# Runtime loops on all five engines replaced by Python unrolling, with the section tables and the marker increments after waits removed

A Trainium2 kernel in raw Bass, reviewed for correctness before it was run.

## The reference

~~~python
import numpy as np
import jax
import jax.numpy as jnp
def _softmax(x, axis=-1):
    return jax.nn.softmax(x, axis=axis)
def _gelu(x):
    return jax.nn.gelu(x, approximate=True)
def _silu(x):
    return jax.nn.silu(x)
def _sigmoid(x):
    return jax.nn.sigmoid(x)
def _layernorm(x, axis=-1, eps=1e-5):
    m = jnp.mean(x, axis=axis, keepdims=True)
    v = jnp.var(x, axis=axis, keepdims=True)
    return (x - m) / jnp.sqrt(v + eps)
def _scatter_add(tgt, idx, src, axis=0):
    return tgt.at[idx].add(src)
def _segment_sum(src, seg, n):
    return jax.ops.segment_sum(src, seg, n)
kernel_name = 'mk_adj_preln_d2_adj_256_b3ee7e'
def setup_inputs(seed: int = 0):
    np.random.seed(seed)
    _w = jnp.asarray
    def _rec_inputs():
        import jax
        import jax.numpy as jnp
        _gk = jax.random.key(seed)
        x = -0.0005146 + 1 * jax.random.normal(jax.random.fold_in(_gk, 1), (8, 2048, 256), jnp.float32)
        _a = jax.random.bernoulli(jax.random.fold_in(_gk, 2), 0.015625, (8, 2048, 2048))
        _a = jnp.logical_or(_a, jnp.swapaxes(_a, -1, -2))
        _a = jnp.logical_or(_a, jnp.eye(2048, dtype=bool))
        adj = _a.astype(jnp.int32)
        return x, adj
    x, adj = _rec_inputs()
    def _L0_gnn_setup():
        import jax, jax.numpy as jnp
        import numpy as np
        B, N, C, OUT, S = (4, 2048, 256, 256, 25)
        DENSITY = 0.008
        key = jax.random.key(seed)
        kA, kX, kW = jax.random.split(key, 3)
        A = jax.random.bernoulli(kA, DENSITY, (B, N, N)).astype(jnp.int32)
        X = jax.random.normal(kX, (B, N, C), dtype=jnp.float32)
        W = jax.random.normal(kW, (2 * C, OUT), dtype=jnp.float32) * np.float32(1.0 / np.sqrt(2 * C))
        b = jnp.zeros((OUT,), dtype=jnp.float32)
        return {'A': A, 'X': X, 'W': W, 'b': b}
    _L0_gnn_all = _L0_gnn_setup()
    _L0_gnn_in = {k: v for k, v in _L0_gnn_all.items() if k in ('W', 'b', )}
    del _L0_gnn_all
    def _L1_gnn_setup():
        import jax, jax.numpy as jnp
        import numpy as np
        B, N, F_IN, F_OUT = (8, 2048, 256, 256)
        key = jax.random.key(seed)
        k1, k2, k3, k4 = jax.random.split(key, 4)
        inp = jax.random.normal(k1, (B, N, F_IN), dtype=jnp.float32)
        adj = jax.random.randint(k2, (B, N, N), 0, 2, dtype=jnp.int32)
        W = jax.random.normal(k3, (F_IN, F_OUT), dtype=jnp.float32) * (1.414 * (6.0 / (F_IN + F_OUT)) ** 0.5)
        a = jax.random.normal(k4, (2 * F_OUT, 1), dtype=jnp.float32) * (1.414 * (6.0 / (2 * F_OUT + 1)) ** 0.5)
        return {'inp': inp, 'adj': adj, 'W': W, 'a': a}
    _L1_gnn_all = _L1_gnn_setup()
    _L1_gnn_in = {k: v for k, v in _L1_gnn_all.items() if k in ('W', 'a', )}
    del _L1_gnn_all
    return {
        "x": x,
        "adj": adj,
        "L0_gnn_W": _L0_gnn_in["W"],
        "L0_gnn_b": _L0_gnn_in["b"],
        "L1_gnn_W": _L1_gnn_in["W"],
        "L1_gnn_a": _L1_gnn_in["a"],
    }
def reference(x, adj, L0_gnn_W, L0_gnn_b, L1_gnn_W, L1_gnn_a):
    import jax
    import jax.numpy as jnp
    def _L0_gnn_ref(A, X, W, b):
        import jax, jax.numpy as jnp
        import numpy as np
        B, N, C, OUT, S = (4, 2048, 256, 256, 25)
        DENSITY = 0.008
        mask = A != 0
        neg_inf = jnp.float32(-jnp.inf)
        pri = -jnp.arange(N, dtype=jnp.float32)
        scores = jnp.where(mask, pri, neg_inf)
        vals, idx = jax.lax.top_k(scores, S)
        valid = vals > neg_inf
        feats = jax.vmap(lambda x, i: x[i])(X, idx)
        feats = jnp.where(valid[..., None], feats, neg_inf)
        agg = feats.max(axis=2)
        degree = mask.sum(axis=-1)
        agg = jnp.where((degree <= S)[..., None], jnp.maximum(agg, 0.0), agg)
        h = jnp.concatenate([X, agg], axis=-1)
        out = jax.nn.relu(jnp.einsum('bnf,fo->bno', h, W) + b)
        return out
    def _L1_gnn_ref(inp, adj, W, a):
        import jax, jax.numpy as jnp
        import numpy as np
        B, N, F_IN, F_OUT = (8, 2048, 256, 256)
        h = jnp.einsum('bnf,fo->bno', inp, W)
        a1 = a[:F_OUT, 0]
        a2 = a[F_OUT:, 0]
        s1 = h @ a1
        s2 = h @ a2
        e = jax.nn.leaky_relu(s1[:, :, None] + s2[:, None, :], negative_slope=0.4)
        att = jnp.where(adj > 0, e, jnp.float32(-1e+20))
        att = jax.nn.softmax(att, axis=1)
        h_prime = jnp.einsum('bij,bjo->bio', att, h)
        return jax.nn.gelu(h_prime, approximate=False)
    h = jnp.maximum(_layernorm(x, axis=-1), 0.0)
    x = x + _L0_gnn_ref(adj, h, L0_gnn_W, L0_gnn_b)
    h = jnp.maximum(_layernorm(x, axis=-1), 0.0)
    x = x + _L1_gnn_ref(h, adj, L1_gnn_W, L1_gnn_a)
    return x
_drawn_inputs = setup_inputs
def setup_inputs(seed=0):
    import zlib
    import numpy as np
    out = dict(_drawn_inputs(seed))
    spreads = {'L0_gnn_b': (0.0, 0.1)}
    factors = {}
    for name, (base, spread) in spreads.items():
        noise = np.random.default_rng([zlib.crc32(name.encode()), seed]).standard_normal(out[name].shape)
        drawn = base * np.exp(spread * noise) if base else spread * noise
        out[name] = jnp.asarray(drawn.astype(out[name].dtype))
    for name, factor in factors.items():
        out[name] = (out[name] * factor).astype(out[name].dtype)
    return out
~~~

## The kernel before

This version passed the check below.

Parts that the change does not touch are left out, as marked.

~~~python
from contextlib import ExitStack
import concourse.bass as bass
from concourse import mybir
fp32 = mybir.dt.float32
bf16 = mybir.dt.bfloat16
i32 = mybir.dt.int32
u8 = mybir.dt.uint8
ALU = mybir.AluOpType
ACT = mybir.ActivationFunctionType
AX = mybir.AxisListType
P = 128
NB, N, C = 8, 2048, 256
TILES = N // P
HALF = N // 2
KEEP = 25
ROWS = N + 1
WORD = 8
WORDS = N // WORD
CHUNKS = (13, 12)
PAIRS = TILES // 2
N_FIRST = 6
EPS = 1e-5
EXP_AND_LN = 6
SLOPE = 0.4
BLOCKED = 1e30
C_ID, C_IOTA = 0, P
C_PACK = C_IOTA + WORD
C_ONE = C_PACK + 16
C_KEY = C_ONE + P
C_COLS = C_KEY + WORDS
# ... lines 31 to 37 left out
def graph_layers(nc, x, adj, W0, b0, W1, a1, const_f, const_i, out):
    ctx = ExitStack()
    with ctx:
        def sb(name, shape, dt):
            return ctx.enter_context(nc.sbuf_tensor(name, shape, dt))
        def ps(name, shape, dt):
            return ctx.enter_context(nc.psum_tensor(name, shape, dt))
        def sem(name):
            return ctx.enter_context(nc.semaphore(name))
        table = [nc.dram_tensor(f"h_table{u}", (ROWS, C), fp32).ap() for u in range(2)]
        edges_t = nc.dram_tensor("edges_t", (NB * N, N), u8).ap()
        x1_dram = nc.dram_tensor("x1_rows", (NB * N, C), fp32).ap()
# ... lines 50 to 118 left out
        S = {n: sem(n) for n in (
            "consts_in", "weights_in", "bf16_ready", "weights_ready", "ones_ready", "zeros_ready", "zrow_stored",
            "signed", "signs_transposed", "bits_ready", "edges_ready", "edges_stored", "words_done", "words_scaled", "words_read",
            "idx_ready", "stats_ready", "ln_ready", "rs0_ready", "norm_ready", "hn_ready",
            "agg_ready", "cat_transposed", "cat_ready", "out0_done", "y1_ready", "y1_transposed", "h1t_ready",
            "h_done", "h_saved", "h_copied", "s_copied",
            "blocked_ready", "val_ready", "relu_ready", "leaky_ready", "exp_ready", "hz_ready", "av_done",
            "sweep_done", "gelu_done", "xo_in", "res_ready", "out_stored", "order",
            "sp_passed", "pool_passed", "dve_passed")}
        adj_in = [sem(f"adj_in{u}") for u in range(2)]
        first_in = [sem(f"first_in{m}") for m in range(PAIRS)]
        xn_in = [sem(f"xn_in{u}") for u in range(2)]
        hn_stored = [sem(f"hn_stored{u}") for u in range(2)]
        l_in = [sem(f"l_in{u}") for u in range(2)]
        x1_stored = [sem(f"x1_stored{u}") for u in range(2)]
        edge_in = [sem(f"edge_in{u}") for u in range(2)]
        gathered = [sem(f"gathered{c}") for c in range(len(CHUNKS))]
        maxed = [sem(f"maxed{c}") for c in range(len(CHUNKS))]
        def blocked_of(jj, drain):
            return gb[0][:, 8:12, :].rearrange("p k c -> p (k c)").bitcast(bf16) if drain and jj else nbt
        def lk_of(jj, u, drain):
            return gb[jj][:, 0:8, :].rearrange("p k c -> p (k c)") if drain and u == 0 else lk[jj]
        SECTIONS = {False: [(0, 0, 1), (2, 1, 3), (6, 3, 4), (8, 4, 5), (10, 5, 7), (14, 7, 8)],
                    True: [(0, 0, 1), (2, 1, 4), (8, 4, 5), (10, 5, 6), (12, 6, 7), (14, 7, 8)]}
        def wait_apart(engine, name, semaphore, value):
            engine.wait_ge(semaphore, value)
            engine.sem_inc(S[name], 1)
        def first_rows(m):
            return h_all[:, 2 * m:2 * m + 2, 0:C]
        block = ctx.enter_context(nc.Block())
        @block.sync
        def _(sp):
            def load_adj(a, u):
                sp.dma_start(ad[u][:, :], adj_rows[bass.ds(a * P, P), :]).then_inc(adj_in[u], 16)
            def load_xn(m, dst, loaded):
                sp.dma_start(dst, x_rows[bass.ds(m * 2 * P, 2 * P), :].rearrange("(k p) c -> p k c", p=P)
                             ).then_inc(loaded, 16)
            def store_hn(tb, k, m, u, src):
                wait_apart(sp, "sp_passed", S["hn_ready"], m + 1)
                sp.dma_start(table[tb][k * 2 * P:(k + 1) * 2 * P, :].rearrange("(k p) c -> p k c", p=P), src
                             ).then_inc(hn_stored[u], 16)
            def load_l(tb, b, t, u):
                sp.dma_start(xl[u][:, :], x_rows[bass.ds(b * N + t * P, P), :]).then_inc(l_in[u], 16)
                sp.dma_start(hl[u][:, 0, :], table[tb][t * P:(t + 1) * P, :]).then_inc(l_in[u], 16)
            def load_edge(bt_, t, u):
                sp.dma_start(edge[u][:, :, :], edges_t[bass.ds(bt_ * N + (t % 8) * 2 * P, 2 * P), :]
                             .rearrange("(k p) n -> p k n", p=P)).then_inc(edge_in[u], 16)
# ... lines 166 to 171 left out
            load_adj(1, 1)
            sp.dma_start(w0[:, :, :], W0.rearrange("(k p) o -> p k o", p=P)).then_inc(S["weights_in"], 16)
            sp.dma_start(w1[:, :, 0:C], W1.rearrange("(k p) o -> p k o", p=P)).then_inc(S["weights_in"], 16)
            sp.dma_start(bias0[:, :], b0.rearrange("(a o) -> a o", a=1)).then_inc(S["weights_in"], 16)
            sp.dma_start(val[0][:, 0:2 * C], a1.rearrange("f a -> a f").to_broadcast([P, 2 * C])).then_inc(S["weights_in"], 16)
            sp.sem_inc(S["edges_stored"], 16)
            wait_apart(sp, "sp_passed", S["ones_ready"], 1)
            for tb in range(2):
                sp.dma_start(table[tb][N:ROWS, :], zrow[:, :]).then_inc(S["zrow_stored"], 16)
            for m in range(PAIRS):
                store_hn(0, m, m, m % 2, first_rows(m))
            for a in range(4):
                wait_apart(sp, "sp_passed", S["signed"], a + 1)
                load_adj(2 + a, a % 2)
            for u in range(2):
                wait_apart(sp, "sp_passed", hn_stored[u], 16 * PAIRS // 2)
            load_l(0, 0, 0, 0)
            def store_edges(b, q):
                g4 = b * 4 + q
                wait_apart(sp, "sp_passed", S["edges_ready"], g4 * 4 + 4)
                wait_apart(sp, "sp_passed", S["edges_stored"], g4 * 16 + 16)
                at = 4 * P * (q % 2)
                sp.dma_start(edges_t.rearrange("(b m p) n -> b p m n", p=P, m=TILES)[bass.ds(b, 1)]
                             .rearrange("b p m n -> p (b m) n")[:, :, q * 4 * P:(q + 1) * 4 * P],
                             stage[:, :, at:at + 4 * P]).then_inc(S["edges_stored"], 16)
            store_edges(0, 0)
            def step(b, tb, t, n, a, l, e, w, last):
                v = b * TILES + t
                u = t % 2
                if n:
                    m = (b + 1) * PAIRS + t - N_FIRST
                    wait_apart(sp, "sp_passed", hn_stored[u], (b + 1) * 64 + (t - N_FIRST) // 2 * 16)
                    load_xn(m, xn[u][:, :, :], xn_in[u])
                if e:
                    nt = (t + 1) % 16
                    eb = b - 1 + (t + 1) // 16
                    if t == 15:
                        wait_apart(sp, "sp_passed", S["edges_stored"], 16 * 4 * eb + 16 * 5)
                    if w:
                        wait_apart(sp, "sp_passed", S["blocked_ready"], (b - 1) * 32 + 2 * t)
                    load_edge(eb, nt, nt % 2)
                if l and not (type(b) is int and b == NB - 1 and t == 15):
                    wait_apart(sp, "sp_passed", S["cat_transposed"], v)
                    wait_apart(sp, "sp_passed", S["stats_ready"], PAIRS + v)
                    if t == 15:
                        for k in range(2):
                            wait_apart(sp, "sp_passed", hn_stored[k], b * 64 + 128)
                        load_l(1 - tb, b + 1, 0, 0)
                    else:
                        load_l(tb, b, t + 1, (t + 1) % 2)
                if a:
                    wait_apart(sp, "sp_passed", S["signed"], v + 5)
                    load_adj(v + 6, u)
                if l:
                    wait_apart(sp, "sp_passed", S["stats_ready"], PAIRS + v + 1)
                    sp.dma_start(x1_dram[bass.ds(v * P, P), :], x1[u][:, :]).then_inc(x1_stored[u], 16)
                if n:
                    if t == N_FIRST:
                        wait_apart(sp, "sp_passed", maxed[1], b * TILES + 1)
                        wait_apart(sp, "sp_passed", S["cat_transposed"], b * TILES)
                    store_hn(1 - tb, t - N_FIRST, m, u, xn[u][:, :, :])
                if t % 4 == 3 and l and not (last and t == 15):
                    store_edges(b + (t + 1) // 16, (t + 1) // 4 % 4)
            def load_xo(bt_, h, f):
                wait_apart(sp, "sp_passed", S["res_ready"], f)
                for u in range(2):
                    wait_apart(sp, "sp_passed", x1_stored[u], bt_ * 128 + 128)
                sp.dma_start(xo[:, :, :], x1_dram[bass.ds(bt_ * N + h * HALF, HALF), :]
                             .rearrange("(k p) c -> p k c", p=P)).then_inc(S["xo_in"], 16)
            def store_out(bt_, h, f):
                wait_apart(sp, "sp_passed", S["res_ready"], f + 1)
                sp.dma_start(out_rows[bass.ds(bt_ * N + h * HALF, HALF), :].rearrange("(k p) c -> p k c", p=P),
                             go[:, :, :]).then_inc(S["out_stored"], 16)
            def round_(b, tb, first=False, last=False, drain=False):
                for t in range(TILES):
                    step(b, tb, t, n=0 <= t - N_FIRST < PAIRS and not last and not drain, a=not drain and not (last and t >= 10),
                         l=not drain, e=(not first or t == 15) and not (drain and t == 15),
                         w=not first and not (type(b) is int and b == 1 and t == 0), last=last)
                    if not first:
                        if t == 1 and not (type(b) is int and b == 1):
                            store_out(b - 2, 1, b * 2 - 3)
                        if t == 4:
                            load_xo(b - 1, 0, b * 2 - 2)
                        if t == 9:
                            store_out(b - 1, 0, b * 2 - 2)
                        if t == 12:
                            load_xo(b - 1, 1, b * 2 - 1)
            round_(0, 0, first=True)
            round_(1, 1)
            with sp.Fori(2, NB - 2, 2) as b:
                round_(b, 0)
                round_(b + 1, 1)
            round_(NB - 2, 0)
            round_(NB - 1, 1, last=True)
            round_(NB, 0, drain=True)
            store_out(NB - 1, 1, 2 * NB - 1)
            wait_apart(sp, "sp_passed", S["out_stored"], 16 * 2 * NB)
        @block.gpsimd
        def _(pool):
            nc.gpsimd.memset(zeros[:, :], 0.0).then_inc(S["zeros_ready"], 1)
            pool.wait_ge(S["zrow_stored"], 32)
            with pool.Fori(0, NB, 2) as b2:
                for tb in range(2):
                    b = b2 + tb
                    for u in range(2):
                        wait_apart(pool, "pool_passed", hn_stored[u], b * 64 + 64)
                    with pool.Fori(0, PAIRS) as i:
                        for u in range(2):
                            g = b * TILES + i * 2 + u
                            wait_apart(pool, "pool_passed", S["idx_ready"], g + 1)
                            k = 0
                            for c, n in enumerate(CHUNKS):
                                wait_apart(pool, "pool_passed", maxed[c], g + 1)
                                for s in range(n):
                                    pool.indirect_dma_start(gb[c][:, s + (c > 0), :], None, table[tb],
                                                            bass.IndirectOffsetOnAxis(idx[u][:, k:k + 1], 0)
                                                            ).then_inc(gathered[c], 16)
                                    k += 1
        @block.scalar
        def _(act):
            def sign(k, a, u):
                act.wait_ge(adj_in[u], k * 16 + 16)
                act.wait_ge(S["words_done"], a)
                nc.scalar.activation(sg[:, :], ad[u][:, :], ACT.Sign).then_inc(S["signed"], 1)
            def evacuate_signs(a, col):
                act.wait_ge(S["signs_transposed"], a + 1)
                nc.scalar.activation(bits, sgt.rearrange("p (m n) -> p m n", n=P), ACT.Square).then_inc(S["bits_ready"], 1)
                act.wait_ge(S["edges_stored"], a // 4 * 16)
                nc.scalar.activation(stage[:, :, bass.ds(col, P)], sgt.rearrange("p (m n) -> p m n", n=P), ACT.Relu
                                     ).then_inc(S["edges_ready"], 1)
            def scale_words(a):
                act.wait_ge(S["words_done"], a + 1)
                nc.scalar.activation(wb[:, :], words, ACT.Identity, scale=float(1 << 20)).then_inc(S["words_scaled"], 1)
            def root(q, u, cols):
                act.wait_ge(S["stats_ready"], q + 1)
                nc.scalar.activation(lnv[u][:, cols], mv[u][:, cols, 1], ACT.Ln, bias=EPS).then_inc(S["ln_ready"], 1)
                act.wait_ge(S["ln_ready"], q + 1)
                nc.scalar.activation(rs0[u][:, cols], lnv[u][:, cols], ACT.Exp, scale=-0.5).then_inc(S["rs0_ready"], 1)
            def norm_pair(q, u, rows):
                act.wait_ge(S["norm_ready"], q + 1)
                for k in range(2):
                    ins = nc.scalar.activation(rows[:, k, :], rows[:, k, :], ACT.Relu,
                                               bias=nmr[u][:, k:k + 1], scale=rs[u][:, k:k + 1])
                ins.then_inc(S["hn_ready"], 1)
            def load_tables():
                act.add_instruction(mybir.InstLoadActFuncSet(
# ... lines 318 to 325 left out
            for m in range(PAIRS):
                u = m % 2
                act.wait_ge(first_in[m], 16)
                root(m, u, slice(0, 2))
                norm_pair(m, u, first_rows(m))
            for a in range(1, 4):
                first_masks(a)
            def blocked(i, k, jj, u, cols, drain):
                act.wait_ge(edge_in[u], k * 16 + 16)
                act.wait_ge(S["val_ready"], i - drain)
                nc.scalar.activation(blocked_of(jj, drain)[:, cols], edge[u][:, jj, cols], ACT.Identity, scale=BLOCKED, bias=-BLOCKED
# ... lines 337 to 357 left out
            def step(b, i, u, t, n, a, l, new, old, fl, drain):
# ... lines 359 to 374 left out
                if l:
                    act.wait_ge(S["cat_transposed"], v + 1)
                    nc.scalar.copy(hcat[:, :, :], ps_t[:, :].rearrange("p (k n) -> p k n", n=P)).then_inc(S["cat_ready"], 1)
                if fl is not None:
# ... lines 379 to 387 left out
                if l:
                    act.wait_ge(S["norm_ready"], PAIRS + v + 1)
                    nc.scalar.activation(y1[:, :], x1[u][:, :], ACT.Relu, bias=nmr[u][:, 2:3], scale=rs[u][:, 2:3]
                                         ).then_inc(S["y1_ready"], 1)
                if old and not (drain and new):
                    exp_part(it - 1, j1, 1, before, 1 - u, drain)
                if l:
                    act.wait_ge(S["y1_transposed"], v + 1)
                    nc.scalar.copy(h1t[:, :, :], ps_t[:, 0:C].rearrange("p (k n) -> p k n", n=P)
                                   ).then_inc(S["h1t_ready"], 1)
                if new:
                    if not t:
                        act.wait_ge(S["s_copied"], b)
                    relu_part(it, j, 0, sweep, u, drain)
                if old and drain and new:
                    exp_part(it - 1, j1, 1, before, 1 - u, drain)
                if t == 0 and new:
                    act.wait_ge(S["h_saved"], b * TILES)
                    act.wait_ge(S["hz_ready"], (b - 1) * 32)
                    nc.scalar.copy(h_all[:, :, :], h_acc[:, :, :]).then_inc(S["h_copied"], 1)
                if l:
                    act.wait_ge(S["h_done"], v + 1)
                    if not (type(b) is int and b == 0):
                        act.wait_ge(S["s_copied"], b)
                        act.wait_ge(S["h_copied"], b)
                    nc.scalar.copy(h_acc[:, bass.ds(i * 2 + u, 1), :].rearrange("p a c -> p (a c)"), ps_l[:, 0:C + 1])
                    nc.scalar.copy(s1_acc[:, bass.ds((i * 2 + u) * P, P)], ps_l[:, 384:384 + P]).then_inc(S["h_saved"], 1)
                if a:
                    scale_words(v + 4)
                if n:
                    norm_pair(PAIRS + v, u, xn[u])
            def round_(b, first=False, last=False, drain=False):
                def pair(i, t0):
                    for u in range(2):
                        t = t0 + u
                        one = type(b) is int and b == 1
                        fl = {1: b * 2 - 3, 9: b * 2 - 2}.get(t) if not first and not (one and t == 1) else None
                        step(b, i, u, t, n=0 <= t - N_FIRST < PAIRS and not last and not drain, a=not drain and not (last and t >= 12),
                             l=not drain, new=not first, old=not first and not (one and t == 0), fl=fl, drain=drain)
                for t0, i0, end in SECTIONS[last]:
                    if end == i0 + 1:
                        pair(i0, t0)
                    else:
                        with act.Fori(i0, end) as i:
                            pair(i, t0)
            round_(0, first=True)
            round_(1)
            with act.Fori(2, NB - 1) as b:
                round_(b)
            round_(NB - 1, last=True)
            round_(NB, drain=True)
            step(NB + 1, 0, 0, 0, n=False, a=False, l=False, new=False, old=True, fl=None, drain=True)
            flush(2 * NB - 1)
        @block.vector
        def _(dve):
            order = S["order"]
            V = nc.vector
            def end_order(o):
                dve.wait_ge(order, o.n)
                dve.sem_clear(order)
            def statistics(o, src, slot, u, ready=None):
                n = o.mark(V.bn_stats(bn6[:, slot, :], src))
                dve.wait_ge(order, n)
# ... lines 451 to 470 left out
            def read_words(o, a):
                dve.wait_ge(S["words_scaled"], a + 1)
                V.tensor_tensor(wv[:, :], keyed, wb[:, :], ALU.min).then_inc(S["words_read"], 1)
            def search(o, a, u, find_words, find_nodes):
                nodes = cand[:, :, :].rearrange("p k w -> p (k w)")
                work = cand2[:, :, :].rearrange("p k w -> p (k w)")
                nw = nn = o.n
                if find_words:
                    wait_apart(dve, "dve_passed", S["words_read"], a + 1)
                if find_nodes:
                    dve.wait_ge(order, nn)
                    nn = o.mark(V.tensor_tensor(cand2[:, :, :], hi[:, :].unsqueeze(2).to_broadcast([P, KEEP, WORD]),
                                                cf[:, C_IOTA:C_IOTA + WORD].unsqueeze(1).to_broadcast([P, KEEP, WORD]),
                                                ALU.subtract))
                if find_words:
# ... lines 486 to 518 left out
                if find_nodes:
                    dve.wait_ge(order, nn)
                    V.tensor_scalar(idx[u][:, :], top2[:, 0:KEEP], -1.0, float(N), ALU.mult, ALU.add
                                    ).then_inc(S["idx_ready"], 1)
            def chunk_max(o, c, g, u=0):
                dve.wait_ge(gathered[c], (g + 1) * (16 * CHUNKS[c]))
                if c > 0:
                    dve.wait_ge(maxed[c - 1], g + 2)
                dst = gb[1][:, 0, :] if c == 0 else hl[u][:, 1, :]
                if c:
                    dve.wait_ge(S["cat_transposed"], g)
                V.tensor_reduce(dst, gb[c][:, :, :].rearrange("p k c -> p c k"), AX.X, ALU.max).then_inc(maxed[c], 1)
            o = Order(order)
            V.memset(zrow[:, :], 0.0)
            V.memset(ones[:, :], 1.0).then_inc(S["ones_ready"], 1)
            for c in range(len(CHUNKS)):
                dve.sem_inc(maxed[c], 1)
            dve.wait_ge(S["consts_in"], 16 * 3)
            V.tensor_copy(cb[:, :], val[1][:, 0:C_COLS]).then_inc(S["bf16_ready"], 1)
            for m in range(PAIRS):
                u = m % 2
                dve.wait_ge(first_in[m], 16)
                if m >= 2:
                    dve.wait_ge(S["hn_ready"], m - 1)
                dve.wait_ge(order, o.n)
                statistics(o, first_rows(m)[:, 0, :], 0, u)
# ... lines 545 to 566 left out
            read_words(o, 2)
            search(o, 2, 1, True, True)
            chunk_max(o, 0, 0)
            end_order(o)
            def item_value(o, i, j, jj, sweep, drain):
                off = blocked_of(jj, drain)
                if not (type(i) is int and i < 2):
                    wait_apart(dve, "dve_passed", S["leaky_ready"], i - 1)
                wait_apart(dve, "dve_passed", S["blocked_ready"], i + 1)
                if sweep:
                    V.tensor_tensor(val[jj][:, 0:HALF], off[:, HALF:N], s1_all[:, HALF:N], ALU.add
                                    ).then_inc(S["val_ready"], 1)
                    return
                dve.wait_ge(order, o.n)
                V.tensor_tensor_reduce(out=val[jj][:, :], in0=off[:, :], in1=s1_all[:, :], scale=1.0, scalar=-3e38,
# ... lines 582 to 591 left out
            def item_leaky(o, i, jj, sweep, u, drain):
                w, q = HALF if sweep else N, lk_of(jj, u, drain)
                dve.wait_ge(S["relu_ready"], i + 1)
                V.scalar_tensor_tensor(out=q[:, 0:w], in0=val[jj][:, 0:w], scalar=SLOPE, in1=q[:, 0:w],
                                       op0=ALU.mult, op1=ALU.add).then_inc(S["leaky_ready"], 1)
            def item_rows(o, i, j, jj, sweep):
                if sweep == 0:
# ... lines 599 to 602 left out
                V.tensor_scalar(hz[jj][:, :], h_all[:, bass.ds(j, 1), 0:C].rearrange("p a c -> p (a c)"),
                                rz[:, bass.ds(j, 1)], None, ALU.mult).then_inc(S["hz_ready"], 1)
            def flush(o, f):
                dve.wait_ge(S["gelu_done"], f + 1)
                dve.wait_ge(S["xo_in"], f * 16 + 16)
                dve.wait_ge(order, o.n)
                V.tensor_tensor(go[:, :, :], go[:, :, :], xo[:, :, :], ALU.add).then_inc(S["res_ready"], 1)
            def take_s1(o, b):
                dve.wait_ge(S["h_saved"], b * TILES)
                if not (type(b) is int and b == 1):
                    dve.wait_ge(S["val_ready"], (b - 1) * 32)
                o.mark(V.tensor_copy(s1_all[:, :], s1_acc[:, :]))
            def take_s2(o, b):
                o.mark(V.tensor_scalar(s2p[:, :], h_acc[:, :, C], 1 - SLOPE, None, ALU.mult))
                V.tensor_scalar(s2n[:, :], h_acc[:, :, C], SLOPE - 1, None, ALU.mult).then_inc(S["s_copied"], 1)
            def step(o, b, i, u, t, n, words, nodes, l, g, new, old, fl, drain):
                v = b * TILES + i * 2 + u
# ... lines 620 to 628 left out
                        take_s1(o, b)
                    item_value(o, it, j, 0, sweep, drain)
                if old and drain:
                    item_leaky(o, it - 1, 1, before, 1 - u, drain)
                if old:
                    if t == 1:
                        wait_apart(dve, "dve_passed", S["h_copied"], b)
                    item_rows(o, it - 2, j2, 0, before)
                    if not t:
                        item_rows(o, it - 1, j1, 1, before)
                if old and not drain:
                    item_leaky(o, it - 1, 1, before, 1 - u, drain)
                if new and not t:
# ... lines 642 to 644 left out
                if l:
                    if n:
                        m = (b + 1) * PAIRS + i * 2 + u - N_FIRST
                        dve.wait_ge(xn_in[u], b * 64 + (i - N_FIRST // 2) * 16 + 16)
                        dve.wait_ge(S["hn_ready"], m - 1)
                        o.mark(V.bn_stats(bn6[:, 0, :], xn[u][:, 0, :]))
                        n3 = o.mark(V.bn_stats(bn6[:, 1, :], xn[u][:, 1, :]))
                    dve.wait_ge(S["out0_done"], v + 1)
                    dve.wait_ge(l_in[u], (b * PAIRS + i) * 32 + 32)
                    dve.wait_ge(x1_stored[u], (b * PAIRS + i) * 16)
                    n1 = o.mark(V.scalar_tensor_tensor(out=x1[u][:, :], in0=ps_l[:, 0:C], scalar=0.0,
                                                       in1=xl[u][:, :], op0=ALU.max, op1=ALU.add))
# ... lines 657 to 662 left out
                    dve.wait_ge(order, n1)
                    V.bn_aggr(mv[u][:, 2, :], bn6[:, 2, :]).then_inc(S["stats_ready"], 1)
                if nodes:
                    search(o, v + 3, u, words, nodes)
# ... lines 667 to 670 left out
                if fl is not None:
                    flush(o, fl)
                if new:
                    item_value(o, it + 1, j + 1, 1, sweep, drain)
                if new and sweep == 0:
                    if not t:
                        wait_apart(dve, "dve_passed", S["s_copied"], b)
                    item_bounds(o, it, j)
                if new and drain:
                    item_leaky(o, it, 0, sweep, u, drain)
                if old and t:
                    item_rows(o, it - 1, j1, 1, before)
                if new and not drain:
                    item_leaky(o, it, 0, sweep, u, drain)
            def round_(b, first=False, last=False, drain=False):
                def pair(i, t0):
                    o = Order(order)
                    for u in range(2):
                        t = t0 + u
                        one = type(b) is int and b == 1
                        fl = {1: b * 2 - 3, 9: b * 2 - 2}.get(t) if not first and not (one and t == 1) else None
                        step(o, b, i, u, t, n=0 <= t - N_FIRST < PAIRS and not last and not drain,
                             words=not drain and not (last and t >= 13), nodes=not drain and not (last and t >= 14),
                             l=not drain, g=not drain and not (last and t == 15),
                             new=not first, old=not first and not (one and t == 0), fl=fl, drain=drain)
                    end_order(o)
                for t0, i0, end in SECTIONS[last]:
                    if end == i0 + 1:
                        pair(i0, t0)
                    else:
                        with dve.Fori(i0, end) as i:
                            pair(i, t0)
            round_(0, first=True)
            round_(1)
            with dve.Fori(2, NB - 1) as b:
                round_(b)
            round_(NB - 1, last=True)
            round_(NB, drain=True)
            o = Order(order)
            step(o, NB + 1, 0, 0, 0, n=False, words=False, nodes=False, l=False, g=False, new=False, old=True,
                 fl=None, drain=True)
            flush(o, 2 * NB - 1)
        @block.tensor
        def _(pe):
            T = nc.tensor
            def transpose_signs(a):
                pe.wait_ge(S["signed"], a + 1)
                pe.wait_ge(S["edges_ready"], a)
                pe.wait_ge(S["words_read"], a)
                for m in range(TILES):
                    ins = T.transpose(sgt[:, m * P:(m + 1) * P], sg[:, m * P:(m + 1) * P], identb)
                ins.then_inc(S["signs_transposed"], 1)
            def make_words(a):
                pe.wait_ge(S["bits_ready"], a + 1)
                pe.wait_ge(S["edges_ready"], a + 1)
                for m in range(TILES):
                    T.matmul(words[:, m * 16:(m + 1) * 16], bits[:, m, :], pack, start=True, stop=True)
# ... lines 728 to 731 left out
            def av(i, jj, u, drain):
                pe.wait_ge(S["exp_ready"], i + 1)
                pe.wait_ge(S["hz_ready"], i + 1)
                for k in range(8):
                    ins = T.matmul(ps_av[:, k * C:(k + 1) * C], lk_of(jj, u, drain)[:, k * P:(k + 1) * P], hz[jj][:, :],
                                   start=False, stop=False)
                ins.then_inc(S["av_done"], 1)
            def open_sweep(f):
                if not (type(f) is int and f == 0):
                    pe.wait_ge(S["gelu_done"], f)
                for k in range(4):
                    T.matmul(ps_av[:, k * 512:(k + 1) * 512], zeros[0:1, 0:P], zeros[0:1, :], start=True, stop=False)
            def close_sweep():
                for k in range(4):
                    ins = T.matmul(ps_av[:, k * 512:(k + 1) * 512], zeros[0:1, 0:P], zeros[0:1, :], start=False, stop=True)
                ins.then_inc(S["sweep_done"], 1)
            def step(b, i, u, t, a, l, old, drain):
                v = b * TILES + i * 2 + u
                it = (b - 1) * 32 + i * 4 + u * 2
                if l:
                    pe.wait_ge(l_in[u], (b * PAIRS + i) * 32 + 32)
                    pe.wait_ge(maxed[1], v + 2)
                    for k in range(4):
                        ins = T.transpose(ps_t[:, k * P:(k + 1) * P], hl[u][:, k // 2, k % 2 * P:(k % 2 + 1) * P], ident)
                    ins.then_inc(S["cat_transposed"], 1)
                    pe.wait_ge(S["cat_ready"], v + 1)
                    pe.wait_ge(S["h_saved"], v)
                    for k in range(4):
                        T.matmul(ps_l[:, 0:C], hcat[:, k, :], w0[:, k, :], start=k == 0, stop=False)
                    T.matmul(ps_l[:, 0:C], ones[:, :], bias0[:, :], start=False, stop=True).then_inc(S["out0_done"], 1)
                if old and t % 8 == 1:
                    open_sweep(b * 2 - 2 + t // 8)
# ... lines 764 to 767 left out
                if l:
                    pe.wait_ge(S["y1_ready"], v + 1)
                    for k in range(2):
                        ins = T.transpose(ps_t[:, k * P:(k + 1) * P], y1[:, k * P:(k + 1) * P], ident)
# ... lines 772 to 774 left out
                if l:
                    pe.wait_ge(S["h1t_ready"], v + 1)
                    for k in range(2):
                        T.matmul(ps_l[:, 0:C + 1], h1t[:, k, :], w1[:, k, :], start=k == 0, stop=k == 1)
# ... lines 779 to 785 left out
            pe.sem_inc(S["av_done"], 1)
            pe.wait_ge(S["bf16_ready"], 1)
            pe.wait_ge(S["ones_ready"], 1)
            pe.wait_ge(S["zeros_ready"], 1)
            for a in range(4):
                transpose_signs(a)
                make_words(a)
            pe.wait_ge(S["consts_in"], 16 * 3)
            pe.wait_ge(S["weights_in"], 16 * 4)
            pe.wait_ge(S["weights_ready"], 1)
            def round_(b, first=False, last=False, drain=False):
                def pair(i, t0):
                    for u in range(2):
                        t = t0 + u
                        step(b, i, u, t, a=not drain and not (last and t >= 12), l=not drain,
                             old=not first and not (type(b) is int and b == 1 and t == 0), drain=drain)
                for t0, i0, end in SECTIONS[last]:
                    if end == i0 + 1:
                        pair(i0, t0)
                    else:
                        with pe.Fori(i0, end) as i:
                            pair(i, t0)
            round_(0, first=True)
            round_(1)
            with pe.Fori(2, NB - 1) as b:
                round_(b)
            round_(NB - 1, last=True)
            round_(NB, drain=True)
            step(NB + 1, 0, 0, 0, a=False, l=False, old=True, drain=True)
def constants():
    import numpy as np
# ... lines 817 to 826 left out
def kernel(x, adj, L0_gnn_W, L0_gnn_b, L1_gnn_W, L1_gnn_a):
# ... lines 828 to 834 left out
    args = [nc.dram_tensor(k, a.shape, mybir.dt.from_np(a.dtype), kind="ExternalInput").ap() for k, a in arrays.items()]
    out = nc.dram_tensor("out_0", (NB, N, C), fp32, kind="ExternalOutput").ap()
# ... lines 837 to 839 left out
~~~

## The change

The change emits all eight batches and all sixteen tiles per batch as straight-line code, so no engine pays for loop registers, branches or register-valued waits. With batch and tile numbers now plain Python integers, the `SECTIONS` tables that grouped similar steps and the `type(b) is int` guards are no longer needed. The `wait_apart` helper and its three marker semaphores go too, because nothing waits on those markers. The dataflow, semaphore protocol and buffer plan are meant to stay the same.

~~~diff
--- before.py
+++ after.py
@@ -122,10 +122,9 @@
             "idx_ready", "stats_ready", "ln_ready", "rs0_ready", "norm_ready", "hn_ready",
             "agg_ready", "cat_transposed", "cat_ready", "out0_done", "y1_ready", "y1_transposed", "h1t_ready",
             "h_done", "h_saved", "h_copied", "s_copied",
             "blocked_ready", "val_ready", "relu_ready", "leaky_ready", "exp_ready", "hz_ready", "av_done",
-            "sweep_done", "gelu_done", "xo_in", "res_ready", "out_stored", "order",
-            "sp_passed", "pool_passed", "dve_passed")}
+            "sweep_done", "gelu_done", "xo_in", "res_ready", "out_stored", "order")}
         adj_in = [sem(f"adj_in{u}") for u in range(2)]
         first_in = [sem(f"first_in{m}") for m in range(PAIRS)]
         xn_in = [sem(f"xn_in{u}") for u in range(2)]
         hn_stored = [sem(f"hn_stored{u}") for u in range(2)]
@@ -137,13 +136,8 @@
         def blocked_of(jj, drain):
             return gb[0][:, 8:12, :].rearrange("p k c -> p (k c)").bitcast(bf16) if drain and jj else nbt
         def lk_of(jj, u, drain):
             return gb[jj][:, 0:8, :].rearrange("p k c -> p (k c)") if drain and u == 0 else lk[jj]
-        SECTIONS = {False: [(0, 0, 1), (2, 1, 3), (6, 3, 4), (8, 4, 5), (10, 5, 7), (14, 7, 8)],
-                    True: [(0, 0, 1), (2, 1, 4), (8, 4, 5), (10, 5, 6), (12, 6, 7), (14, 7, 8)]}
-        def wait_apart(engine, name, semaphore, value):
-            engine.wait_ge(semaphore, value)
-            engine.sem_inc(S[name], 1)
         def first_rows(m):
             return h_all[:, 2 * m:2 * m + 2, 0:C]
         block = ctx.enter_context(nc.Block())
         @block.sync
@@ -153,9 +147,9 @@
             def load_xn(m, dst, loaded):
                 sp.dma_start(dst, x_rows[bass.ds(m * 2 * P, 2 * P), :].rearrange("(k p) c -> p k c", p=P)
                              ).then_inc(loaded, 16)
             def store_hn(tb, k, m, u, src):
-                wait_apart(sp, "sp_passed", S["hn_ready"], m + 1)
+                sp.wait_ge(S["hn_ready"], m + 1)
                 sp.dma_start(table[tb][k * 2 * P:(k + 1) * 2 * P, :].rearrange("(k p) c -> p k c", p=P), src
                              ).then_inc(hn_stored[u], 16)
             def load_l(tb, b, t, u):
                 sp.dma_start(xl[u][:, :], x_rows[bass.ds(b * N + t * P, P), :]).then_inc(l_in[u], 16)
@@ -174,23 +168,23 @@
             sp.dma_start(w1[:, :, 0:C], W1.rearrange("(k p) o -> p k o", p=P)).then_inc(S["weights_in"], 16)
             sp.dma_start(bias0[:, :], b0.rearrange("(a o) -> a o", a=1)).then_inc(S["weights_in"], 16)
             sp.dma_start(val[0][:, 0:2 * C], a1.rearrange("f a -> a f").to_broadcast([P, 2 * C])).then_inc(S["weights_in"], 16)
             sp.sem_inc(S["edges_stored"], 16)
-            wait_apart(sp, "sp_passed", S["ones_ready"], 1)
+            sp.wait_ge(S["ones_ready"], 1)
             for tb in range(2):
                 sp.dma_start(table[tb][N:ROWS, :], zrow[:, :]).then_inc(S["zrow_stored"], 16)
             for m in range(PAIRS):
                 store_hn(0, m, m, m % 2, first_rows(m))
             for a in range(4):
-                wait_apart(sp, "sp_passed", S["signed"], a + 1)
+                sp.wait_ge(S["signed"], a + 1)
                 load_adj(2 + a, a % 2)
             for u in range(2):
-                wait_apart(sp, "sp_passed", hn_stored[u], 16 * PAIRS // 2)
+                sp.wait_ge(hn_stored[u], 16 * PAIRS // 2)
             load_l(0, 0, 0, 0)
             def store_edges(b, q):
                 g4 = b * 4 + q
-                wait_apart(sp, "sp_passed", S["edges_ready"], g4 * 4 + 4)
-                wait_apart(sp, "sp_passed", S["edges_stored"], g4 * 16 + 16)
+                sp.wait_ge(S["edges_ready"], g4 * 4 + 4)
+                sp.wait_ge(S["edges_stored"], g4 * 16 + 16)
                 at = 4 * P * (q % 2)
                 sp.dma_start(edges_t.rearrange("(b m p) n -> b p m n", p=P, m=TILES)[bass.ds(b, 1)]
                              .rearrange("b p m n -> p (b m) n")[:, :, q * 4 * P:(q + 1) * 4 * P],
                              stage[:, :, at:at + 4 * P]).then_inc(S["edges_stored"], 16)
@@ -199,57 +193,57 @@
                 v = b * TILES + t
                 u = t % 2
                 if n:
                     m = (b + 1) * PAIRS + t - N_FIRST
-                    wait_apart(sp, "sp_passed", hn_stored[u], (b + 1) * 64 + (t - N_FIRST) // 2 * 16)
+                    sp.wait_ge(hn_stored[u], (b + 1) * 64 + (t - N_FIRST) // 2 * 16)
                     load_xn(m, xn[u][:, :, :], xn_in[u])
                 if e:
                     nt = (t + 1) % 16
                     eb = b - 1 + (t + 1) // 16
                     if t == 15:
-                        wait_apart(sp, "sp_passed", S["edges_stored"], 16 * 4 * eb + 16 * 5)
+                        sp.wait_ge(S["edges_stored"], 16 * 4 * eb + 16 * 5)
                     if w:
-                        wait_apart(sp, "sp_passed", S["blocked_ready"], (b - 1) * 32 + 2 * t)
+                        sp.wait_ge(S["blocked_ready"], (b - 1) * 32 + 2 * t)
                     load_edge(eb, nt, nt % 2)
-                if l and not (type(b) is int and b == NB - 1 and t == 15):
-                    wait_apart(sp, "sp_passed", S["cat_transposed"], v)
-                    wait_apart(sp, "sp_passed", S["stats_ready"], PAIRS + v)
+                if l and not (b == NB - 1 and t == 15):
+                    sp.wait_ge(S["cat_transposed"], v)
+                    sp.wait_ge(S["stats_ready"], PAIRS + v)
                     if t == 15:
                         for k in range(2):
-                            wait_apart(sp, "sp_passed", hn_stored[k], b * 64 + 128)
+                            sp.wait_ge(hn_stored[k], b * 64 + 128)
                         load_l(1 - tb, b + 1, 0, 0)
                     else:
                         load_l(tb, b, t + 1, (t + 1) % 2)
                 if a:
-                    wait_apart(sp, "sp_passed", S["signed"], v + 5)
+                    sp.wait_ge(S["signed"], v + 5)
                     load_adj(v + 6, u)
                 if l:
-                    wait_apart(sp, "sp_passed", S["stats_ready"], PAIRS + v + 1)
+                    sp.wait_ge(S["stats_ready"], PAIRS + v + 1)
                     sp.dma_start(x1_dram[bass.ds(v * P, P), :], x1[u][:, :]).then_inc(x1_stored[u], 16)
                 if n:
                     if t == N_FIRST:
-                        wait_apart(sp, "sp_passed", maxed[1], b * TILES + 1)
-                        wait_apart(sp, "sp_passed", S["cat_transposed"], b * TILES)
+                        sp.wait_ge(maxed[1], b * TILES + 1)
+                        sp.wait_ge(S["cat_transposed"], b * TILES)
                     store_hn(1 - tb, t - N_FIRST, m, u, xn[u][:, :, :])
                 if t % 4 == 3 and l and not (last and t == 15):
                     store_edges(b + (t + 1) // 16, (t + 1) // 4 % 4)
             def load_xo(bt_, h, f):
-                wait_apart(sp, "sp_passed", S["res_ready"], f)
+                sp.wait_ge(S["res_ready"], f)
                 for u in range(2):
-                    wait_apart(sp, "sp_passed", x1_stored[u], bt_ * 128 + 128)
+                    sp.wait_ge(x1_stored[u], bt_ * 128 + 128)
                 sp.dma_start(xo[:, :, :], x1_dram[bass.ds(bt_ * N + h * HALF, HALF), :]
                              .rearrange("(k p) c -> p k c", p=P)).then_inc(S["xo_in"], 16)
             def store_out(bt_, h, f):
-                wait_apart(sp, "sp_passed", S["res_ready"], f + 1)
+                sp.wait_ge(S["res_ready"], f + 1)
                 sp.dma_start(out_rows[bass.ds(bt_ * N + h * HALF, HALF), :].rearrange("(k p) c -> p k c", p=P),
                              go[:, :, :]).then_inc(S["out_stored"], 16)
             def round_(b, tb, first=False, last=False, drain=False):
                 for t in range(TILES):
                     step(b, tb, t, n=0 <= t - N_FIRST < PAIRS and not last and not drain, a=not drain and not (last and t >= 10),
                          l=not drain, e=(not first or t == 15) and not (drain and t == 15),
-                         w=not first and not (type(b) is int and b == 1 and t == 0), last=last)
+                         w=not first and not (b == 1 and t == 0), last=last)
                     if not first:
-                        if t == 1 and not (type(b) is int and b == 1):
+                        if t == 1 and not (b == 1):
                             store_out(b - 2, 1, b * 2 - 3)
                         if t == 4:
                             load_xo(b - 1, 0, b * 2 - 2)
                         if t == 9:
@@ -257,37 +251,32 @@
                         if t == 12:
                             load_xo(b - 1, 1, b * 2 - 1)
             round_(0, 0, first=True)
             round_(1, 1)
-            with sp.Fori(2, NB - 2, 2) as b:
-                round_(b, 0)
-                round_(b + 1, 1)
-            round_(NB - 2, 0)
+            for b in range(2, NB - 1):
+                round_(b, b % 2)
             round_(NB - 1, 1, last=True)
             round_(NB, 0, drain=True)
             store_out(NB - 1, 1, 2 * NB - 1)
-            wait_apart(sp, "sp_passed", S["out_stored"], 16 * 2 * NB)
+            sp.wait_ge(S["out_stored"], 16 * 2 * NB)
         @block.gpsimd
         def _(pool):
             nc.gpsimd.memset(zeros[:, :], 0.0).then_inc(S["zeros_ready"], 1)
             pool.wait_ge(S["zrow_stored"], 32)
-            with pool.Fori(0, NB, 2) as b2:
-                for tb in range(2):
-                    b = b2 + tb
-                    for u in range(2):
-                        wait_apart(pool, "pool_passed", hn_stored[u], b * 64 + 64)
-                    with pool.Fori(0, PAIRS) as i:
-                        for u in range(2):
-                            g = b * TILES + i * 2 + u
-                            wait_apart(pool, "pool_passed", S["idx_ready"], g + 1)
-                            k = 0
-                            for c, n in enumerate(CHUNKS):
-                                wait_apart(pool, "pool_passed", maxed[c], g + 1)
-                                for s in range(n):
-                                    pool.indirect_dma_start(gb[c][:, s + (c > 0), :], None, table[tb],
-                                                            bass.IndirectOffsetOnAxis(idx[u][:, k:k + 1], 0)
-                                                            ).then_inc(gathered[c], 16)
-                                    k += 1
+            for b in range(NB):
+                tb = b % 2
+                for u in range(2):
+                    pool.wait_ge(hn_stored[u], b * 64 + 64)
+                for t in range(TILES):
+                    g, u, k = b * TILES + t, t % 2, 0
+                    pool.wait_ge(S["idx_ready"], g + 1)
+                    for c, n in enumerate(CHUNKS):
+                        pool.wait_ge(maxed[c], g + 1)
+                        for s in range(n):
+                            pool.indirect_dma_start(gb[c][:, s + (c > 0), :], None, table[tb],
+                                                    bass.IndirectOffsetOnAxis(idx[u][:, k:k + 1], 0)
+                                                    ).then_inc(gathered[c], 16)
+                            k += 1
         @block.scalar
         def _(act):
             def sign(k, a, u):
                 act.wait_ge(adj_in[u], k * 16 + 16)
@@ -406,9 +395,9 @@
                     act.wait_ge(S["hz_ready"], (b - 1) * 32)
                     nc.scalar.copy(h_all[:, :, :], h_acc[:, :, :]).then_inc(S["h_copied"], 1)
                 if l:
                     act.wait_ge(S["h_done"], v + 1)
-                    if not (type(b) is int and b == 0):
+                    if not (b == 0):
                         act.wait_ge(S["s_copied"], b)
                         act.wait_ge(S["h_copied"], b)
                     nc.scalar.copy(h_acc[:, bass.ds(i * 2 + u, 1), :].rearrange("p a c -> p (a c)"), ps_l[:, 0:C + 1])
                     nc.scalar.copy(s1_acc[:, bass.ds((i * 2 + u) * P, P)], ps_l[:, 384:384 + P]).then_inc(S["h_saved"], 1)
@@ -419,21 +408,17 @@
             def round_(b, first=False, last=False, drain=False):
                 def pair(i, t0):
                     for u in range(2):
                         t = t0 + u
-                        one = type(b) is int and b == 1
+                        one = b == 1
                         fl = {1: b * 2 - 3, 9: b * 2 - 2}.get(t) if not first and not (one and t == 1) else None
                         step(b, i, u, t, n=0 <= t - N_FIRST < PAIRS and not last and not drain, a=not drain and not (last and t >= 12),
                              l=not drain, new=not first, old=not first and not (one and t == 0), fl=fl, drain=drain)
-                for t0, i0, end in SECTIONS[last]:
-                    if end == i0 + 1:
-                        pair(i0, t0)
-                    else:
-                        with act.Fori(i0, end) as i:
-                            pair(i, t0)
+                for i in range(PAIRS):
+                    pair(i, 2 * i)
             round_(0, first=True)
             round_(1)
-            with act.Fori(2, NB - 1) as b:
+            for b in range(2, NB - 1):
                 round_(b)
             round_(NB - 1, last=True)
             round_(NB, drain=True)
             step(NB + 1, 0, 0, 0, n=False, a=False, l=False, new=False, old=True, fl=None, drain=True)
@@ -475,9 +460,9 @@
                 nodes = cand[:, :, :].rearrange("p k w -> p (k w)")
                 work = cand2[:, :, :].rearrange("p k w -> p (k w)")
                 nw = nn = o.n
                 if find_words:
-                    wait_apart(dve, "dve_passed", S["words_read"], a + 1)
+                    dve.wait_ge(S["words_read"], a + 1)
                 if find_nodes:
                     dve.wait_ge(order, nn)
                     nn = o.mark(V.tensor_tensor(cand2[:, :, :], hi[:, :].unsqueeze(2).to_broadcast([P, KEEP, WORD]),
                                                 cf[:, C_IOTA:C_IOTA + WORD].unsqueeze(1).to_broadcast([P, KEEP, WORD]),
@@ -569,11 +554,11 @@
             chunk_max(o, 0, 0)
             end_order(o)
             def item_value(o, i, j, jj, sweep, drain):
                 off = blocked_of(jj, drain)
-                if not (type(i) is int and i < 2):
-                    wait_apart(dve, "dve_passed", S["leaky_ready"], i - 1)
-                wait_apart(dve, "dve_passed", S["blocked_ready"], i + 1)
+                if not (i < 2):
+                    dve.wait_ge(S["leaky_ready"], i - 1)
+                dve.wait_ge(S["blocked_ready"], i + 1)
                 if sweep:
                     V.tensor_tensor(val[jj][:, 0:HALF], off[:, HALF:N], s1_all[:, HALF:N], ALU.add
                                     ).then_inc(S["val_ready"], 1)
                     return
@@ -608,9 +593,9 @@
                 dve.wait_ge(order, o.n)
                 V.tensor_tensor(go[:, :, :], go[:, :, :], xo[:, :, :], ALU.add).then_inc(S["res_ready"], 1)
             def take_s1(o, b):
                 dve.wait_ge(S["h_saved"], b * TILES)
-                if not (type(b) is int and b == 1):
+                if not (b == 1):
                     dve.wait_ge(S["val_ready"], (b - 1) * 32)
                 o.mark(V.tensor_copy(s1_all[:, :], s1_acc[:, :]))
             def take_s2(o, b):
                 o.mark(V.tensor_scalar(s2p[:, :], h_acc[:, :, C], 1 - SLOPE, None, ALU.mult))
@@ -631,9 +616,9 @@
                 if old and drain:
                     item_leaky(o, it - 1, 1, before, 1 - u, drain)
                 if old:
                     if t == 1:
-                        wait_apart(dve, "dve_passed", S["h_copied"], b)
+                        dve.wait_ge(S["h_copied"], b)
                     item_rows(o, it - 2, j2, 0, before)
                     if not t:
                         item_rows(o, it - 1, j1, 1, before)
                 if old and not drain:
@@ -673,9 +658,9 @@
                 if new:
                     item_value(o, it + 1, j + 1, 1, sweep, drain)
                 if new and sweep == 0:
                     if not t:
-                        wait_apart(dve, "dve_passed", S["s_copied"], b)
+                        dve.wait_ge(S["s_copied"], b)
                     item_bounds(o, it, j)
                 if new and drain:
                     item_leaky(o, it, 0, sweep, u, drain)
                 if old and t:
@@ -686,24 +671,20 @@
                 def pair(i, t0):
                     o = Order(order)
                     for u in range(2):
                         t = t0 + u
-                        one = type(b) is int and b == 1
+                        one = b == 1
                         fl = {1: b * 2 - 3, 9: b * 2 - 2}.get(t) if not first and not (one and t == 1) else None
                         step(o, b, i, u, t, n=0 <= t - N_FIRST < PAIRS and not last and not drain,
                              words=not drain and not (last and t >= 13), nodes=not drain and not (last and t >= 14),
                              l=not drain, g=not drain and not (last and t == 15),
                              new=not first, old=not first and not (one and t == 0), fl=fl, drain=drain)
                     end_order(o)
-                for t0, i0, end in SECTIONS[last]:
-                    if end == i0 + 1:
-                        pair(i0, t0)
-                    else:
-                        with dve.Fori(i0, end) as i:
-                            pair(i, t0)
+                for i in range(PAIRS):
+                    pair(i, 2 * i)
             round_(0, first=True)
             round_(1)
-            with dve.Fori(2, NB - 1) as b:
+            for b in range(2, NB - 1):
                 round_(b)
             round_(NB - 1, last=True)
             round_(NB, drain=True)
             o = Order(order)
@@ -736,9 +717,9 @@
                     ins = T.matmul(ps_av[:, k * C:(k + 1) * C], lk_of(jj, u, drain)[:, k * P:(k + 1) * P], hz[jj][:, :],
                                    start=False, stop=False)
                 ins.then_inc(S["av_done"], 1)
             def open_sweep(f):
-                if not (type(f) is int and f == 0):
+                if not (f == 0):
                     pe.wait_ge(S["gelu_done"], f)
                 for k in range(4):
                     T.matmul(ps_av[:, k * 512:(k + 1) * 512], zeros[0:1, 0:P], zeros[0:1, :], start=True, stop=False)
             def close_sweep():
@@ -797,18 +778,14 @@
                 def pair(i, t0):
                     for u in range(2):
                         t = t0 + u
                         step(b, i, u, t, a=not drain and not (last and t >= 12), l=not drain,
-                             old=not first and not (type(b) is int and b == 1 and t == 0), drain=drain)
-                for t0, i0, end in SECTIONS[last]:
-                    if end == i0 + 1:
-                        pair(i0, t0)
-                    else:
-                        with pe.Fori(i0, end) as i:
-                            pair(i, t0)
+                             old=not first and not (b == 1 and t == 0), drain=drain)
+                for i in range(PAIRS):
+                    pair(i, 2 * i)
             round_(0, first=True)
             round_(1)
-            with pe.Fori(2, NB - 1) as b:
+            for b in range(2, NB - 1):
                 round_(b)
             round_(NB - 1, last=True)
             round_(NB, drain=True)
             step(NB + 1, 0, 0, 0, a=False, l=False, old=True, drain=True)
~~~

## The check

The check is the build for the chip, then a run in the instruction-level simulator with its race detector on. The run must end, and the outputs must be finite and agree with the reference within bounds. The ways it can end:

A. it passes
B. a data race: two accesses to the same memory (SBUF, PSUM or DRAM) that nothing orders, a PSUM bank conflict among them
C. a semaphore race: a wait that different increments can meet, or an increment or clear that is not ordered with a wait and can change what the wait sees
D. deadlock or hang: instructions wait on each other for ever, whether the build finds the cycle, the simulator stops, or the run times out
E. NaN or inf turns up in an output or on the way
F. wrong values: finite, but they differ from the reference by more than the check allows
G. a read of memory that was never written or still holds another tile's data, or an access out of bounds
H. the build refuses the kernel: no space, an operand or instruction that the hardware rules do not allow, or a check of the builder such as low-precision accumulation
I. the chip stops the program with an error

## The review, before the run

**Marker semaphores.** `wait_apart` did `engine.wait_ge(...)` followed by `engine.sem_inc(S[name], 1)`. No shown line waits on `sp_passed`, `pool_passed` or `dve_passed`, so the increment released nobody. Each replaced call keeps the same semaphore and value; compared one by one across sync, gpsimd and vector, none is dropped. Runs of plain waits were already accepted: PE issues `bf16_ready`, `ones_ready`, `zeros_ready`, `signed`, `edges_ready` and `words_read` in a row. Longer wait runs on SP and DVE are therefore not a new form.

**Representative t against real t.** Before, section `(2, 1, 3)` ran i=1,2 with t reported as 2,3; now `pair(i, 2 * i)` reports 4,5 for i=2. Any test that separates those values would change behaviour.
- `0 <= t - N_FIRST < PAIRS` is true for 6..13, and no section straddles 6 or 14 in the rounds that use it.
- `t % 8 == 1` and the `fl` keys 1 and 9 fall in the single-pair sections i=0 and i=4.
- In the last round the limits 12, 13 and 14 fall in single-pair sections.
- `not t` and `t == 1` occur only at i=0.

All visible tests agree. The sync engine already used the real t.

**Batch coverage.** SP ran rounds 0, 1, the loop 2..5, then 6, 7 and the drain. Now `range(2, NB - 1)` gives 2..6 with `b % 2`, the same table parity. ACT, DVE and PE had `Fori(2, NB - 1)`, which is the same range.

**Guards.** `i < 2` holds only for items 0 and 1 of round 1, since later rounds start at 32. `f == 0` occurs only at b=1, t=1. `b == NB - 1 and t == 15` still skips the load after the last tile. No new branch is taken.

**Gathers.** Pool still waits `hn_stored[u]` at `b * 64 + 64`, then `idx_ready` at g+1, then `maxed[c]` at g+1. `k` resets once per tile and runs 0..24 over both chunks. Per tile, `gathered` grows by 208 and 192, matching `(g + 1) * (16 * CHUNKS[c])`. The largest wait is 128 × 208 = 26624. The old last round already used this as an immediate value.

**DMA semaphores in flight.** `edges_stored` waits for the previous store. `l_in` waits for both of its loads. `hn_stored` waits for the previous store of that slot before the buffer is reloaded. `x1_stored` gates the next write of `x1[u]`. These waits still ask for full totals, which the Trainium skill's DMA page requires.

**Same-engine order on DVE.** The Trainium skill's VectorE page says program order alone does not protect a read after a write. The `order` semaphore supplies that protection. Each pair still ends with `dve.wait_ge(order, o.n)` and `dve.sem_clear(order)`. If a loop edge had been giving hidden order, unrolling would expose it. However, boundary 3→4, the 7→0 round boundary and most last-round boundaries were already straight-line and clean.

**PSUM.** `ps_av`, `ps_t`, `ps_l`, `sgt` and `words` keep their visible producers and waits. `open_sweep` still clears all four banks once per sweep after `gelu_done`.

**Operands, space and numerics.** `bass.ds` with integer starts was already used at i=0 of round 0. No tensor changes size, three semaphores are freed, and the arithmetic is identical.

**Least trusted place.** It is the removed separation of waits together with the program's size. The static program grows to several thousand instructions per busy engine, including 128 × 25 = 3200 gathers on Pool. Executed work hardly changes, so simulation should not lengthen, but the chip build handles much more code. A builder reason for keeping waits apart would most plausibly concern register-valued waits, which are now gone.

Chances: A 70%, B 7%, C 4%, D 9%, E 1%, F 2%, G 1%, H 5%, I 1%.

Forecast: A.

## The result

The version passed the check. It also gave the right result on a Trainium2 chip.

## Why

The pass holds because, as far as the printed lines show, the unrolled code executes the same waits, with the same values, in the same per-engine order. No run with a part left out is shown, so the slips named below are not run.

**Markers.** `engine.sem_inc(S[name], 1)` raised three semaphores that no printed line waits on. Each replaced call keeps its semaphore and value. Plain waits in a row were already on DVE before the change: `out0_done`, `l_in[u]` and `x1_stored[u]` follow one another in `step`. PE had six in its prologue. Deleting a wait along with its marker would have been the dangerous slip. For example, `load_adj` without its `signed` wait could overwrite `ad[u]` while ACT's `Sign` is still reading it.

**Trip coverage.** Sync used to run rounds 0, 1, 2..5, 6, 7 and the drain, and `range(2, NB - 1)` now supplies 2..6. The other four engines cover the same batches, Pool with `range(NB)` and no drain. One round too few or too many on one engine could leave another waiting for a count that never comes, or add increments that release it early.

**Output chain.** `store_out` runs at t=1 in rounds 2..8 (7 times), at t=9 in rounds 1..8 (8 times) and once at the end. That is 16 stores, so `sp.wait_ge(S["out_stored"], 16 * 2 * NB)` asks for exactly 256. DVE's `fl` guard `one and t == 1` skips the same case as sync's `not (b == 1)`. If only one of the two had kept its guard, `f` would have been -1 on one side and the counts would have parted.

**Real t in place of the section's t.** In ordinary rounds, section `(2, 1, 3)` covered real t 2..5 and `(10, 5, 7)` covered 10..13. In the last round `(2, 1, 4)` covered 2..7. The limits of the printed tests are 0, 1, 6, 9, 14 and, in the last round, 12, 13, 14 and 15. None changes inside a grouped range where it applies; the limit 6 lies inside 2..7, but `not last` turns that test off there.

**Guards.** `i < 2` is true only for items 0 and 1 of round 1, as `(b - 1) * 32` starts at 32 in round 2. All later items still wait for `leaky_ready` at `i - 1` before `val[jj]` is rewritten.

**Gathers.** `g, u, k = b * TILES + t, t % 2, 0` resets `k` per tile, so the chunks take columns 0..12 and 13..24. A reset inside the chunk loop would have gathered the first 12 neighbours twice and dropped the last 12. `gathered` grows by 208 and 192 per tile, as `chunk_max` expects. `maxed[c]` starts at 1 through `dve.sem_inc(maxed[c], 1)`, so tile 0 passes `g + 1`.

**DVE order.** Each pair still ends with `end_order`, which waits for all marked instructions before `dve.sem_clear(order)`. For the marked instructions this closes the former loop edges without the branch: 1→2 and 5→6 in ordinary rounds, 1→2 and 2→3 in the last round, and 7→0 of the batch loop. A cleared `order` with a marked instruction still in flight would have let a late increment satisfy a wait of the next pair.

The run settles that the build takes the larger program. It does not settle why the markers were there, or whether the new form is faster. Lines left out of the listing are covered only by the pass itself.

## On a chip

This version did give the right result on a Trainium2 chip, but how many runs that rests on is not shown. A simulator pass alone leaves timing open. The cost of fetching the longer instruction streams is not measured in anything shown.

## The review in hindsight

The forecast was right. The deciding step was the comparison of the grouped t with the real t, together with the round-by-round coverage: "All visible tests agree." With the waits unchanged, what the unrolling still altered was the loop branches and the program's size.

One argument was wider than the code allows. The review said "the 7→0 round boundary" was already straight-line. On DVE that held between rounds 0 and 1 and from the end of round 7 on; between the rounds inside `Fori(2, NB - 1)` it was a loop edge. For the marked instructions the conclusion stands on `end_order(o)`, whose two lines the review quoted.

The precedent for adjacent waits was taken from PE and carried to sync and DVE. DVE's own three waits before the `x1[u]` write were a closer one. The remark that separated waits would concern register-valued waits was a guess that no run tests.

## What to carry to other kernels

When runtime loops are unrolled, list every test on the loop index and check that no limit falls inside a range that the old loop ran with one representative value. Count the rounds and the increments per engine, and compare the guards that two engines must share. Before dropping a semaphore, check that nothing waits on it and that each wait beside it stays. Where same-engine order matters, find the explicit wait that replaces any order a loop edge might have given.
